# A change to a kernel

A Trainium2 kernel in Tile for eight cores. Each change is traced through the code before it is run; then its result is given, and at the end why.

## The inputs

From the reference program:

~~~python
kernel_name = 'mk_seq_preln_d1_jaxref_r8_60642f'
_drawn_inputs = setup_float32
def setup_float32(seed: int=0):
    np.random.seed(seed)
    _w = jnp.asarray
    def _L0_attn_setup():
        import jax, jax.numpy as jnp
        import numpy as np
        COSINE_SIM_SCALE = 8.0
        LN_EPS = 1e-05
        HEADS = 8
        def _l2norm(t, eps=1e-12):
            return t * jax.lax.rsqrt(jnp.sum(t * t, axis=-1, keepdims=True) + eps)
        key = jax.random.key(0)
        k1, k2, k3 = jax.random.split(key, 3)
        b, n, dim = (2, 256, 128)
        inner = 64
        return {'x': jax.random.normal(k1, (b, n, dim), dtype=jnp.float32), 'ln_w': jnp.ones((dim,), dtype=jnp.float32), 'ln_b': jnp.zeros((dim,), dtype=jnp.float32), 'w_qkv': jax.random.normal(k2, (dim, 3 * inner), dtype=jnp.float32) * 0.02, 'w_out': jax.random.normal(k3, (inner, dim), dtype=jnp.float32) * 0.02}
    _L0_attn_in = _L0_attn_setup()
    def _L0_ffn_setup():
        import jax, jax.numpy as jnp
        import numpy as np
        D, H, O, E, TOPK = (128, 512, 128, 8, 2)
        B, S = (4, 128)
        key = jax.random.key(0)
        ks = jax.random.split(key, 12)
        std = 0.02
        return {'hidden_states': jax.random.normal(ks[0], (B, S, D), dtype=jnp.float32), 'norm_weight': jnp.ones((D,), dtype=jnp.float32), 'router_w': jax.random.normal(ks[1], (E, D), dtype=jnp.float32) * std, 'sw1': jax.random.normal(ks[2], (D, H), dtype=jnp.float32) * (1.0 / np.sqrt(D)), 'sb1': jnp.zeros((H,), dtype=jnp.float32), 'sw2': jax.random.normal(ks[3], (H, O), dtype=jnp.float32) * (1.0 / np.sqrt(H)), 'sb2': jnp.zeros((O,), dtype=jnp.float32), 'ew1': jax.random.normal(ks[4], (E, D, H), dtype=jnp.float32) * (1.0 / np.sqrt(D)), 'eb1': jnp.zeros((E, H), dtype=jnp.float32), 'ew2': jax.random.normal(ks[5], (E, H, O), dtype=jnp.float32) * (1.0 / np.sqrt(H)), 'eb2': jnp.zeros((E, O), dtype=jnp.float32)}
    _L0_ffn_in = _L0_ffn_setup()
    _d = {'L0_attn_x': _L0_attn_in['x'], 'L0_attn_ln_w': _L0_attn_in['ln_w'], 'L0_attn_ln_b': _L0_attn_in['ln_b'], 'L0_attn_w_qkv': _L0_attn_in['w_qkv'], 'L0_attn_w_out': _L0_attn_in['w_out'], 'L0_ffn_norm_weight': _L0_ffn_in['norm_weight'], 'L0_ffn_router_w': _L0_ffn_in['router_w'], 'L0_ffn_sw1': _L0_ffn_in['sw1'], 'L0_ffn_sb1': _L0_ffn_in['sb1'], 'L0_ffn_sw2': _L0_ffn_in['sw2'], 'L0_ffn_sb2': _L0_ffn_in['sb2'], 'L0_ffn_ew1': _L0_ffn_in['ew1'], 'L0_ffn_eb1': _L0_ffn_in['eb1'], 'L0_ffn_ew2': _L0_ffn_in['ew2'], 'L0_ffn_eb2': _L0_ffn_in['eb2']}
    _x0 = _d['L0_attn_x']
    _d['L0_attn_x'] = jax.random.normal(jax.random.fold_in(jax.random.key(0), 1), (32, 256, 128), dtype=_x0.dtype)
    del _x0
    return _d
def setup_float32(seed=0):
    import zlib
    import numpy as np
    out = dict(_drawn_inputs(seed))
    spreads = {'L0_attn_ln_w': (1.0, 0.2),
     'L0_attn_ln_b': (0.0, 0.277),
     'L0_ffn_norm_weight': (1.0, 0.2),
     'L0_ffn_sb1': (0.0, 0.1),
     'L0_ffn_sb2': (0.0, 0.1),
     'L0_ffn_eb1': (0.0, 0.1),
     'L0_ffn_eb2': (0.0, 0.1)}
    factors = {}
    for name, (base, spread) in spreads.items():
        noise = np.random.default_rng([zlib.crc32(name.encode()), seed]).standard_normal(out[name].shape)
        drawn = base * np.exp(spread * noise) if base else spread * noise
        out[name] = jnp.asarray(drawn.astype(out[name].dtype))
    for name, factor in factors.items():
        out[name] = (out[name] * factor).astype(out[name].dtype)
    return out
def setup_inputs():
    return {k: jnp.asarray(v).astype(jnp.bfloat16) for k, v in setup_float32(0).items()}
~~~

## The kernel

This version passes the check below.

~~~python
from concourse import mybir
import concourse.bass as bass
from concourse.masks import make_identity
ACT = mybir.ActivationFunctionType
ALU = mybir.AluOpType
AX = mybir.AxisListType
F32 = mybir.dt.float32
BF = mybir.dt.bfloat16
LIMIT = 1.5
def input_shard_spec():
    return {"L0_attn_x": (("core_a", "core_b", "hbm"), None, None)}
class Buf:
    def __init__(self, make=None, ring=None):
        self.make, self.ring = make, ring
        self.writers, self.readers = [], []
        self.t = None
        self.before = None
class Op:
    __slots__ = ("ready", "opts", "deps", "bufs", "new", "prio", "lat", "start", "end", "eng", "fn", "order", "step", "user")
class Plan:
    def __init__(self):
        self.ops, self.free, self.ring_log, self.dma_free = [], {}, {}, 0.0
        self.slots = {}
    def op(self, opts, prio, r=(), w=(), after=(), lat=0.2, order=(), step=None):
        o = Op()
        o.opts, o.prio, o.lat, o.start, o.ready = opts, prio, lat, None, 0.0
        deps = set(after)
        o.new = []
        for b in r:
            deps.update(b.writers)
        for b in w:
            deps.update(b.readers)
            if not b.writers and b.make is not None:
                o.new.append(b)
        for b in r:
            b.readers.append(o)
        for b in w:
            b.writers.append(o)
        o.deps, o.bufs, o.order, o.step, o.user = deps, list(r) + list(w), list(order), step, (prio if prio >= 1000 else 0)
        self.ops.append(o)
        return o
    def run(self, t0, floor=None):
        todo, self.ops = self.ops, []
        for k in (floor or {}):
            self.free[k] = max(self.free.get(k, t0), floor[k])
        waiting = list(todo)
        order = []
        below = {o: 0.0 for o in todo}
        indeg, succ = {o: 0 for o in todo}, {o: [] for o in todo}
        for o in todo:
            for d in o.deps | set(o.order):
                if d in below:
                    succ[d].append(o)
                    indeg[o] += 1
        ready, topo = [o for o in todo if not indeg[o]], []
        while ready:
            o = ready.pop()
            topo.append(o)
            for n in succ[o]:
                indeg[n] -= 1
                if not indeg[n]:
                    ready.append(n)
        for o in reversed(topo):
            dur = min(d for _, d, _ in o.opts)
            for n in succ[o]:
                below[o] = max(below[o], below[n] + (o.step if o.step is not None and o in n.order else o.lat))
            below[o] += dur
            o.prio = -below[o] + o.user
        while waiting:
            cand = []
            for o in waiting:
                est = t0
                ok = all(d.start is not None for d in o.order)
                if not ok:
                    continue
                for d in o.deps:
                    if d.start is None:
                        ok = False
                        break
                    est = max(est, d.end + d.lat, d.ready)
                if not ok:
                    continue
                for b in o.new:
                    if b.ring is None:
                        continue
                    log = self.ring_log.setdefault(b.ring, [])
                    n = self.slots[b.ring]
                    if len(log) >= n:
                        for u in log[-n].writers + log[-n].readers:
                            if u.start is None:
                                ok = False
                                break
                            est = max(est, u.end + 0.2)
                    if not ok:
                        break
                if not ok:
                    continue
                best = None
                for eng, dur, fn in o.opts:
                    s = max([est] + [self.free.get(e, t0) for e in eng])
                    if best is None or s + dur < best[0] - 1e-9:
                        best = (s + dur, s, eng, dur, fn)
                cand.append((best, o))
            assert cand, "plan is stuck"
            first = min(cand, key=lambda c: (c[0][1], c[1].prio))
            (_, s0, e0, d0, _), _ = first
            pick = first
            for c in cand:
                if set(c[0][2]) & set(e0) and c[1].prio < pick[1].prio and c[0][1] <= s0 + 0.3 * d0:
                    pick = c
            (end, s, eng, dur, fn), o = pick
            o.start, o.end, o.eng, o.fn = s, end, eng, fn
            for e in eng:
                self.free[e] = end
            for b in o.new:
                if b.ring is not None:
                    self.ring_log[b.ring].append(b)
            waiting.remove(o)
            order.append(o)
            for b in o.new:
                b.t = b.make()
            fn()
        return max(o.end for o in order)
def kernel(tc, ins, outs):
    nc = tc.nc
    out = outs[0]
    x_d = ins["L0_attn_x"]
    P, D, H, E, NB = 128, 128, 512, 8, 4
    NE = E + 1
    EPS = 1e-5
    import contextlib
    with contextlib.ExitStack() as st:
        cp = st.enter_context(tc.sbuf_pool(name="const", bufs=1))
        hp = st.enter_context(tc.sbuf_pool(name="hid", bufs=5))
        fb = st.enter_context(tc.sbuf_pool(name="fall", bufs=2))
        dp = st.enter_context(tc.tile_pool(name="dram", bufs=NB, space=bass.MemoryType.DRAM))
        pools = {"s": (st.enter_context(tc.psum_pool(name="ps_s", bufs=2)), 2),
                 "a": (st.enter_context(tc.psum_pool(name="ps_a", bufs=2)), 2),
                 "h": (st.enter_context(tc.psum_pool(name="ps_h", bufs=3)), 3),
                 "y": (st.enter_context(tc.psum_pool(name="ps_y", bufs=1)), 1)}
        pl = Plan()
        for k, (_, n) in pools.items():
            pl.slots[k] = n
        pl.slots["hid"] = 5
        uid = [0]
        def sb(shape, dt, nm):
            uid[0] += 1
            nm = f"{nm}_{uid[0]}"
            return Buf(lambda: cp.tile(shape, dt, name=nm))
        def ps(shape, dt, nm, tag):
            pool = pools[tag][0]
            return Buf(lambda: pool.tile(shape, dt, name=nm, tag=tag), ring=tag)
        def mm(cols, n=1, ghz=1.95):
            return n * max(cols / ghz / 1e3, 0.03)
        x_sb = cp.tile([P, NB, 2, D], BF, name="x_sb")
        rowa = cp.tile([2, D], BF, name="rowa")
        rowb = cp.tile([1 + E, D], BF, name="rowb")
        wqkv = cp.tile([D, 192], BF, name="wqkv")
        w1r = cp.tile([D, NE, H], BF, name="w1r")
        w2 = cp.tile([P, NE, 4, D], BF, name="w2")
        wout = cp.tile([P, D], BF, name="wout")
        b2 = cp.tile([P, D], BF, name="b2")
        ident = cp.tile([P, P], BF, name="ident")
        X = [Buf() for _ in range(NB)]
        LNR, WQ, NWR, W1S, W2S, WO, B2, ID, KON, MASK, SEL = (Buf() for _ in range(11))
        W1R = [Buf() for _ in range(NE)]
        dma_t, hw_t, last_load = [0.0], [0.7], {}
        def load(eng, dst, src, us, w):
            hw_t[0] += 0.37
            start = max(dma_t[0], hw_t[0])
            dma_t[0] = start + us
            e = nc.sync if eng == "S" else nc.scalar
            def go():
                e.dma_start(out=dst, in_=src)
            o = pl.op([(eng, 0.37 if eng == "S" else 0.73, go)], 0, w=w, order=last_load.get(eng, ()))
            last_load[eng] = [o]
            o.ready = start + us + 0.95
            return o
        load("S", x_sb[:, 0, :, :], x_d[0, :, :].rearrange("(t p) d -> p t d", p=P), 0.37, [X[0]])
        load("A", rowa[0:1, :], ins["L0_attn_ln_w"][:].unsqueeze(0), 0.0, [LNR])
        load("A", rowa[1:2, :], ins["L0_attn_ln_b"][:].unsqueeze(0), 0.0, [LNR])
        pl.op([("A", 1.3, lambda: nc.scalar.preload_act_table_set("natural_log_exp_and_others"))], 0)
        load("S", x_sb[:, 1, :, :], x_d[1, :, :].rearrange("(t p) d -> p t d", p=P), 0.37, [X[1]])
        load("S", wqkv[:], ins["L0_attn_w_qkv"][:, :], 0.27, [WQ])
        for b in range(2, NB):
            load("S", x_sb[:, b, :, :], x_d[b, :, :].rearrange("(t p) d -> p t d", p=P), 0.37, [X[b]])
        load("S", rowb[E:E + 1, :], ins["L0_ffn_norm_weight"][:].unsqueeze(0), 0.0, [NWR])
        load("S", w1r[:, 0, :], ins["L0_ffn_sw1"][:, :], 0.37, [W1R[0]])
        load("S", rowb[0:E, :], ins["L0_ffn_router_w"][:, :], 0.0, [NWR])
        for e in range(0, E, 2):
            load("S", w1r[:, 1 + e:3 + e, :], ins["L0_ffn_ew1"][e:e + 2, :, :].rearrange("e d h -> d e h"), 0.8, W1R[1 + e:3 + e])
        ZW = Buf()
        def zero_pads():
            nc.gpsimd.memset(wout[:], 0.0)
            nc.gpsimd.memset(b2[:], 0.0)
        pl.op([("G", 0.35, lambda: make_identity(nc, ident[:]))], 0, w=[ID])
        pl.op([("G", 0.3, zero_pads)], 0, w=[ZW])
        o = load("S", wout[0:64, :], ins["L0_attn_w_out"][:, :], 0.1, [WO])
        o.deps.update(ZW.writers)
        load("S", w2[:, 0, :, :], ins["L0_ffn_sw2"][:, :].rearrange("(c p) o -> p c o", c=4), 0.73, [W2S])
        for e in range(0, E, 4):
            load("S", w2[:, 1 + e:5 + e, :, :].rearrange("p e c o -> p (e c) o"), ins["L0_ffn_ew2"][e:e + 4, :, :].rearrange("e (c p) o -> p (e c) o", c=4), 2.9, [W2S])
        o = load("S", b2[0:E, :], ins["L0_ffn_eb2"][:, :], 0.0, [B2])
        o.deps.update(ZW.writers)
        o = load("S", b2[E:E + 1, :], ins["L0_ffn_sb2"][:].unsqueeze(0), 0.0, [B2])
        o.deps.update(ZW.writers)
        epsc = cp.tile([P, 3], F32, name="epsc")
        id0 = cp.tile([P, 1], F32, name="id0")
        onesf = cp.tile([P, 1], F32, name="onesf")
        maskf = cp.tile([P, P], F32, name="maskf")
        sel = cp.tile([E, E, P], BF, name="sel")
        def consts():
            nc.gpsimd.memset(epsc[:, 0:1], EPS * EPS)
            nc.gpsimd.memset(epsc[:, 1:2], 1e-12)
            nc.gpsimd.memset(epsc[:, 2:3], 1e-8 * EPS)
            nc.gpsimd.memset(onesf[:], 1.0)
            nc.gpsimd.tensor_copy(out=id0[:], in_=ident[:, 0:1])
        pl.op([("G", 0.3, consts)], 0, w=[KON], r=[ID])
        qkp, vaug, combp, onp, p16, m16, vh = [], [], [], [], [], [], []
        for i in range(NB):
            qkp.append(cp.tile([P, 2, 2, 8, 32], BF, name=f"qkp{i}"))
            vaug.append(cp.tile([P, 2, 8, 9], BF, name=f"vaug{i}"))
            combp.append(cp.tile([P, 2, P], BF, name=f"combp{i}"))
            onp.append(cp.tile([P, 2, P], BF, name=f"onp{i}"))
            p16.append(cp.tile([P, 2, 16], F32, name=f"p16{i}"))
            m16.append(cp.tile([P, 2, 8], F32, name=f"m16{i}"))
            vh.append(cp.tile([P, 2, D], BF, name=f"vh{i}"))
        ZQ = [Buf() for _ in range(NB)]
        ZO = [Buf() for _ in range(NB)]
        def zero_q(eng, i):
            eng.memset(qkp[i][:], 0.0)
            eng.memset(qkp[i][:, :, 0, :, 8:9], -1.0)
            eng.memset(qkp[i][:, :, 1, :, 8:9], 1.0)
            eng.memset(vaug[i][:, :, :, 8:9], 1.0)
        def zero_o(i):
            nc.gpsimd.memset(onp[i][:], 0.0)
            nc.gpsimd.memset(p16[i][:], 0.0)
            nc.gpsimd.memset(m16[i][:], 0.0)
            nc.gpsimd.memset(vh[i][:, :, 0:1], 1.0)
            nc.gpsimd.memset(combp[i][:], 0.0)
            nc.gpsimd.memset(combp[i][:, :, E:E + 1], 1.0)
        def mask():
            nc.gpsimd.memset(maskf[:], 0.0)
            nc.gpsimd.affine_select(out=maskf[:], in_=maskf[:], pattern=[[-1, P]], compare_op=ALU.is_ge, fill=-1e30, base=0,
                                    channel_multiplier=1)
        for i in range(NB):
            if i < 3:
                pl.op([("D", 0.65, lambda i=i: zero_q(nc.vector, i))], 1, w=[ZQ[i]])
            else:
                pl.op([("G", 1.1, lambda i=i: zero_q(nc.gpsimd, i))], 1, w=[ZQ[i]])
        for i in range(NB):
            pl.op([("G", 0.75, lambda i=i: zero_o(i))], 22 + 16 * i, w=[ZO[i]])
        pl.op([("G", 0.5, mask)], 3, w=[MASK])
        pl.op([("G", 1.0, lambda: nc.gpsimd.tensor_copy(out=sel[:], in_=ident[0:E, 0:E].unsqueeze(2).to_broadcast([E, E, P])))],
              23, w=[SEL], r=[ID])
        lncol = cp.tile([P, 2], F32, name="lncol")
        nrcol = cp.tile([P, 1 + E], F32, name="nrcol")
        cT = cp.tile([P, P], BF, name="cT")
        cTf = cp.tile([P, P], F32, name="cTf")
        rhl = cp.tile([P, 2, E], BF, name="rhl")
        wor = cp.tile([P, 2, E], BF, name="wor")
        woT = cp.tile([P, P], BF, name="woT")
        w1 = cp.tile([D, NE, 4, P], BF, name="w1")
        LN, NR, CT, CTF, RHL, WOR, WOT = (Buf() for _ in range(7))
        W1, W1Z = [Buf() for _ in range(NE)], [Buf() for _ in range(NE)]
        v = ps([P, 2], BF, "lnps", "a")
        pl.op([("T", 0.1, lambda v=v: nc.tensor.transpose(v.t[:], rowa[:], ident[0:2, 0:2]))], 5, r=[LNR, ID], w=[v])
        pl.op([("D", 0.08, lambda v=v: nc.vector.tensor_copy(out=lncol[:], in_=v.t[:]))], 5, r=[v], w=[LN])
        v = ps([P, 10], BF, "nrps", "h")
        pl.op([("T", 0.1, lambda v=v: nc.tensor.transpose(v.t[:, 0:1 + E], rowb[:], ident[0:1 + E, 0:1 + E]))], 39, r=[NWR, ID], w=[v])
        pl.op([("D", 0.08, lambda v=v: nc.vector.tensor_copy(out=nrcol[:], in_=v.t[:, 0:1 + E]))], 39, r=[v], w=[NR])
        nwc = nrcol[:, E:E + 1]
        pl.op([("D", 0.16, lambda: nc.vector.tensor_scalar(cT[:], ident[:], id0[:], nwc, ALU.subtract, ALU.mult))], 39, r=[NR, KON, ID], w=[CT])
        def split(src, dst):
            nc.vector.tensor_scalar(dst[:, 0, :], src[:], -1.0, None, ALU.mult)
            nc.vector.scalar_tensor_tensor(dst[:, 1, :], src[:], -1.0, dst[:, 0, :], ALU.mult, ALU.subtract)
        def split_pos(src, dst):
            nc.vector.tensor_copy(out=dst[:, 0, :], in_=src[:])
            nc.vector.tensor_tensor(dst[:, 1, :], src[:], dst[:, 0, :], ALU.subtract)
        def router():
            pl.op([("D", 0.2, lambda: nc.vector.tensor_scalar(cTf[:], ident[:], -1.0 / D, nwc, ALU.add, ALU.mult))], 36, r=[NR], w=[CTF])
            v = ps([P, E], F32, "rC_ps", "h")
            pl.op([("T", 0.3, lambda v=v: nc.tensor.matmul(v.t[:], cTf[:], nrcol[:, 0:E], start=True, stop=True))], 36, r=[CTF], w=[v])
            pl.op([("D", 0.4, lambda v=v: split(v.t, rhl))], 36, r=[v], w=[RHL])
            v = ps([P, P], BF, "woT_ps", "h")
            pl.op([("T", 0.1, lambda v=v: nc.tensor.transpose(v.t[:], wout[:], ident[:]))], 36, r=[WO, ID], w=[v])
            pl.op([("D", 0.15, lambda v=v: nc.vector.tensor_copy(out=woT[:], in_=v.t[:]))], 36, r=[v], w=[WOT])
            v = ps([P, E], F32, "wor_ps", "h")
            def wor_mm(v):
                nc.tensor.matmul(v.t[:], woT[:], rhl[:, 0, :], start=True, stop=False)
                nc.tensor.matmul(v.t[:], woT[:], rhl[:, 1, :], start=False, stop=True)
            pl.op([("T", 0.3, lambda v=v: wor_mm(v))], 36, r=[WOT, RHL], w=[v])
            pl.op([("D", 0.4, lambda v=v: split_pos(v.t, wor))], 36, r=[v], w=[WOR])
        def prep(e, prio):
            v = ps([P, H], F32, "w1ps", "h")
            def go():
                nc.tensor.matmul(v.t[:], cT[:], w1r[:, e, :], start=True, stop=True)
            pl.op([("T", 0.45, go)], prio, r=[CT, W1R[e]], w=[v])
            pl.op([("A", 0.48, lambda: nc.scalar.copy(w1[:, e, :, :], v.t[:].rearrange("d (c p) -> d c p", c=4)))],
                  prio, r=[v], w=[W1Z[e]])
        def biases():
            pl.op([("S", 0.37, lambda: nc.sync.dma_start(out=w1[0:1, 0, :, :].rearrange("o c p -> o (c p)"),
                                                        in_=ins["L0_ffn_sb1"][:].unsqueeze(0)))], 41, r=[W1Z[0]], w=[W1[0]], lat=2.1)
            pl.op([("S", 0.37, lambda: nc.sync.dma_start(out=w1[0:1, 1:NE, :, :].rearrange("o e c p -> o (e c p)"),
                                                        in_=ins["L0_ffn_eb1"][:, :].rearrange("e h -> (e h)").unsqueeze(0)))],
                  41, r=W1Z[1:], w=W1[1:], lat=2.1)
        ssa = cp.tile([P, NB, 32], F32, name="ssa")
        rka = cp.tile([P, NB, 32], F32, name="rka")
        every = cp.tile([P, NB + 1, 8, 2 * D], BF, name="every")
        QK = [Buf() for _ in range(NB)]
        VA = [Buf() for _ in range(NB)]
        RK = [Buf() for _ in range(NB)]
        XRT = [sb([P, 256], BF, "xrT") for _ in range(NB)]
        def attn1(b, pr):
            mv, rs1, xn, xT, sq = sb([P, 2, 2], F32, "mv"), sb([P, 2], F32, "rs1"), sb([P, 2, D], BF, "xn"), \
                sb([P, 2, P], BF, "xT"), sb([P, 2, P], F32, "sq")
            st6 = cp.tile([P, 2, 6], F32, name=f"st6_{b}")
            S6 = [Buf(), Buf()]
            for t in range(2):
                pl.op([("D", 0.2, lambda t=t: nc.vector.bn_stats(st6[:, t, :], x_sb[:, b, t, :]))], pr, r=[X[b]], w=[S6[t]], lat=0.13)
            for t in range(2):
                pl.op([("D", 0.08, lambda t=t: nc.vector.bn_aggr(mv.t[:, t, :], st6[:, t, :]))], pr, r=[S6[t]], w=[mv])
            LNV = sb([P, 2], F32, "lnv")
            pl.op([("A", 0.19, lambda: nc.scalar.activation(LNV.t[:], mv.t[:, :, 1], ACT.Ln, bias=epsc[:, 0:1], scale=1.0 + EPS))],
                  pr, r=[mv, KON], w=[LNV])
            pl.op([("A", 0.1, lambda: nc.scalar.activation(rs1.t[:], LNV.t[:], ACT.Exp, scale=-0.5))], pr, r=[LNV], w=[rs1])
            XN = [Buf(), Buf()]
            xn.writers = []
            for t in range(2):
                def go(eng, t=t):
                    eng.tensor_scalar(xn.t[:, t, :], x_sb[:, b, t, :], mv.t[:, t, 0:1], rs1.t[:, t:t + 1], ALU.subtract, ALU.mult)
                pl.op([("D", 0.22, lambda go=go: go(nc.vector)), ("G", 0.76, lambda go=go: go(nc.gpsimd))], pr, r=[rs1], w=[xn])
            tag = "a" if b < 2 else "h"
            xps = ps([P, 2, P], BF, "xT_ps", tag)
            def tr():
                for t in range(2):
                    nc.tensor.transpose(xps.t[:, t, :], xn.t[:, t, :], ident[:])
            pl.op([("T", 0.22, tr)], pr, r=[xn, ID], w=[xps])
            pl.op([("A", 0.45, lambda: nc.scalar.activation(xT.t[:], xps.t[:], ACT.Identity, bias=lncol[:, 1:2], scale=lncol[:, 0:1])),
                   ("D", 0.32, lambda: nc.vector.tensor_scalar(xT.t[:], xps.t[:], lncol[:, 0:1], lncol[:, 1:2], ALU.mult, ALU.add))],
                  pr, r=[xps, LN], w=[xT])
            qps = ps([P, 2, 192], F32, "qkv_ps", tag)
            def proj():
                for t in range(2):
                    nc.tensor.matmul(qps.t[:, t, :], xT.t[:, t, :], wqkv[:], start=True, stop=True)
            pl.op([("T", 0.32, proj)], pr, r=[xT, WQ], w=[qps])
            pl.op([("A", 0.26, lambda: nc.scalar.activation(sq.t[:], qps.t[:, :, 0:128], ACT.Square))], pr, r=[qps], w=[sq])
            pl.op([("D", 0.34, lambda: nc.vector.tensor_reduce(ssa[:, b, :], sq.t[:].rearrange("p t (g d) -> p (t g) d", d=8),
                                                              AX.X, ALU.add))], pr, r=[sq], w=[RK[b]])
            SS = Buf()
            SS.writers = list(RK[b].writers)
            LK = sb([P, 32], F32, "lk")
            pl.op([("A", 0.21, lambda: nc.scalar.activation(LK.t[:], ssa[:, b, :], ACT.Ln, bias=epsc[:, 1:2]))], pr, r=[SS, KON], w=[LK])
            pl.op([("A", 0.12, lambda: nc.scalar.activation(rka[:, b, :], LK.t[:], ACT.Exp, scale=-0.5))], pr, r=[LK], w=[RK[b]])
            pl.op([("A", 0.16, lambda: nc.scalar.copy(vaug[b][:, :, :, 0:8], qps.t[:, :, 128:192].rearrange("p t (h d) -> p t h d", d=8)))],
                  pr + 0.5, r=[qps, ZQ[b]], w=[VA[b]])
            for t in range(2):
                pl.op([("D", 0.2, lambda t=t: nc.vector.tensor_tensor(
                    qkp[b][:, t, :, :, 0:8].rearrange("p q h d -> p (q h) d"),
                    qps.t[:, t, 0:128].rearrange("p (g d) -> p g d", d=8),
                    rka[:, b, t * 16:(t + 1) * 16].unsqueeze(2).to_broadcast([P, 16, 8]), ALU.mult))], pr, r=[qps, RK[b], ZQ[b]], w=[QK[b]])
        def rawx(b, pr):
            v = ps([P, 2, P], BF, "xr_ps", "h")
            def tr():
                for t in range(2):
                    nc.tensor.transpose(v.t[:, t, :], x_sb[:, b, t, :], ident[:])
            pl.op([("T", 0.22, tr)], pr, r=[X[b], ID], w=[v], order=QK[max(b, 1)].writers)
            pl.op([("A", 0.27, lambda: nc.scalar.copy(XRT[b].t[:], v.t[:].rearrange("p t f -> p (t f)"))),
                   ("D", 0.2, lambda: nc.vector.tensor_copy(out=XRT[b].t[:], in_=v.t[:].rearrange("p t f -> p (t f)")))],
                  pr, r=[v], w=[XRT[b]])
        def qk_transposes(b, dst):
            for g in range(2):
                for q in range(2):
                    for t in range(2):
                        nc.tensor.transpose(dst[:, q, g, t * 128:(t + 1) * 128],
                                            qkp[b][:, t, q, g * 4:(g + 1) * 4, :].rearrange("p h d -> p (h d)"), ident[:])
        def row_max(batches):
            for b in batches:
                qT_ps = pools["y"][0].tile([P, 2, 2, 256], BF, name="qTm_ps", tag="y")
                qk_transposes(b, qT_ps)
                qT = fb.tile([P, 2, 2, 256], BF, name="qTm")
                nc.vector.tensor_copy(out=qT[:], in_=qT_ps[:])
                for t in range(2):
                    for r in range(4):
                        sm = pools["y"][0].tile([P, 2, 256], F32, name="sm", tag="y")
                        for g in range(2):
                            nc.tensor.matmul(sm[:, g, 0:128 * (t + 1)], qT[32 * r:32 * r + 32, 0, g, t * 128:(t + 1) * 128],
                                             qT[32 * r:32 * r + 32, 1, g, 0:128 * (t + 1)],
                                             start=True, stop=True, tile_position=(32 * r, 0))
                        sx = fb.tile([P, 2, 256], F32, name="sx")
                        if t:
                            nc.vector.tensor_copy(out=sx[:, :, 0:128], in_=sm[:, :, 0:128])
                        nc.vector.tensor_tensor(sx[:, :, t * 128:(t + 1) * 128], sm[:, :, t * 128:(t + 1) * 128],
                                                maskf[:].unsqueeze(1).to_broadcast([P, 2, 128]), ALU.add)
                        m = fb.tile([P, 2], F32, name="mx")
                        nc.vector.tensor_reduce(m[:], sx[:, :, 0:128 * (t + 1)], AX.X, ALU.max)
                        for g in range(2):
                            nc.vector.tensor_scalar(qkp[b][:, t, 0, 4 * g + r, 8:9], m[:, g:g + 1], -1.0, -1.0, ALU.mult, ALU.add)
        def check(batches, pr):
            n, b0 = len(batches), batches[0]
            okc, ok1 = cp.tile([P, n], F32, name=f"okc{b0}"), cp.tile([P, n], F32, name=f"ok1{b0}")
            flag = cp.tile([1, 1], mybir.dt.int32, name=f"flag{b0}")
            OK, OK1, FL = Buf(), Buf(), Buf()
            def either(dur, go):
                return [("D", dur, lambda: go(nc.vector)), ("G", dur + 0.11, lambda: go(nc.gpsimd))]
            for i, b in enumerate(batches):
                n2, n3 = sb([P, 32], F32, "n2"), sb([P, 32], F32, "n3")
                pl.op(either(0.1, lambda e, b=b, n2=n2: e.tensor_tensor(n2.t[:], ssa[:, b, :], rka[:, b, :], ALU.mult)), pr, r=[RK[b]], w=[n2])
                pl.op(either(0.1, lambda e, b=b, n2=n2, n3=n3: e.tensor_tensor(n3.t[:], n2.t[:], rka[:, b, :], ALU.mult)),
                      pr, r=[RK[b], n2], w=[n3])
                pl.op([("D", 0.1, lambda i=i, n3=n3: nc.vector.tensor_reduce(okc[:, i:i + 1], n3.t[:], AX.X, ALU.max))], pr, r=[n3], w=[OK], lat=0.13)
            pl.op([("D", 0.07, lambda: nc.vector.tensor_scalar(ok1[:], okc[:], LIMIT, None, ALU.is_le))], pr, r=[OK], w=[OK1])
            v = ps([1, 1], F32, "cnt_ps", "h")
            def count():
                for i in range(n):
                    nc.tensor.matmul(v.t[:], ok1[:, i:i + 1], onesf[:], start=(i == 0), stop=(i == n - 1))
            pl.op([("T", 0.06 * n, count)], pr, r=[OK1, KON], w=[v])
            pl.op([("D", 0.08, lambda: nc.vector.tensor_copy(out=flag[:], in_=v.t[:]))], pr, r=[v], w=[FL], lat=0.1)
            def branch():
                ok = nc.values_load(flag[0:1, 0:1], engines=[mybir.EngineType.PE, mybir.EngineType.DVE], min_val=0, max_val=n * P)
                with tc.If(ok < n * P):
                    row_max(batches)
            pl.op([("TD", 1.1, branch)], pr, r=[FL, MASK, ID] + [QK[b] for b in batches], w=[SAFE[b] for b in batches])
        SAFE = [Buf() for _ in range(NB)]
        S = [dict() for _ in range(NB)]
        def attn2(b, pr):
            s = S[b]
            qps = ps([P, 2, 2, 256], BF, "qT_ps", "a")
            qT = sb([P, 2, 2, 256], BF, "qT")
            pl.op([("T", 0.6, lambda: qk_transposes(b, qps.t))], pr, r=[QK[b], SAFE[b], ID], w=[qps])
            for q in range(2):
                pl.op([("D", 0.33, lambda q=q: nc.vector.tensor_copy(out=qT.t[:, q, :, :], in_=qps.t[:, q, :, :])),
                       ("A", 0.48, lambda q=q: nc.scalar.copy(qT.t[:, q, :, :], qps.t[:, q, :, :]))], pr, r=[qps], w=[qT])
            pT0 = cp.tile([P, 4, 2, 256], BF, name=f"pT0_{b}")
            pT1 = cp.tile([P, 4, 2, 128], BF, name=f"pT1_{b}")
            P0, P1 = [Buf(), Buf()], [Buf(), Buf()]
            M0, M1 = [Buf(), Buf()], [Buf(), Buf()]
            for r in range(4):
                v = ps([P, 2, 256], F32, "s0", "s")
                def sc(r=r, v=v):
                    for g in range(2):
                        nc.tensor.matmul(v.t[:, g, :], qT.t[32 * r:32 * r + 32, 1, g, 0:128], qT.t[32 * r:32 * r + 32, 0, g, :],
                                         start=True, stop=True, tile_position=(32 * r, 0))
                pl.op([("T", 0.35, sc)], pr, r=[qT], w=[v])
                pl.op([("A", 0.48, lambda r=r, v=v: nc.scalar.activation(pT0[:, r, :, :], v.t[:], ACT.Exp, scale=8.0))], pr, r=[v], w=[P0[r // 2]])
                if r % 2:
                    def am(r=r):
                        nc.gpsimd.affine_select(out=pT0[:, r - 1:r + 1, :, 0:128], in_=pT0[:, r - 1:r + 1, :, 0:128],
                                                pattern=[[0, 4], [1, 128]], compare_op=ALU.is_ge, fill=0.0, base=0, channel_multiplier=-1)
                    pl.op([("G", 0.58, am)], pr, r=[P0[r // 2]], w=[M0[r // 2]])
            for r in range(4):
                v = ps([P, 2, 128], F32, "s1", "s")
                def sc1(r=r, v=v):
                    for g in range(2):
                        nc.tensor.matmul(v.t[:, g, :], qT.t[32 * r:32 * r + 32, 1, g, 128:256], qT.t[32 * r:32 * r + 32, 0, g, 128:256],
                                         start=True, stop=True, tile_position=(32 * r, 0))
                pl.op([("T", 0.25, sc1)], pr, r=[qT], w=[v])
                pl.op([("A", 0.26, lambda r=r, v=v: nc.scalar.activation(pT1[:, r, :, :], v.t[:], ACT.Exp, scale=8.0))], pr, r=[v], w=[P1[r // 2]])
                if r % 2:
                    def am1(r=r):
                        nc.gpsimd.affine_select(out=pT1[:, r - 1:r + 1, :, :], in_=pT1[:, r - 1:r + 1, :, :], pattern=[[0, 4], [1, 128]],
                                                compare_op=ALU.is_ge, fill=0.0, base=0, channel_multiplier=-1)
                    pl.op([("G", 0.58, am1)], pr, r=[P1[r // 2]], w=[M1[r // 2]])
            ops_ = ps([P, 2, 8, 9], F32, "o_ps", "a")
            def av():
                for r in range(4):
                    for g in range(2):
                        h = g * 4 + r
                        nc.tensor.matmul(ops_.t[:, 0, h, :], pT0[:, r, g, 0:128], vaug[b][:, 0, h, :], start=True, stop=True)
                        nc.tensor.matmul(ops_.t[:, 1, h, :], pT0[:, r, g, 128:256], vaug[b][:, 0, h, :], start=True, stop=False)
                        nc.tensor.matmul(ops_.t[:, 1, h, :], pT1[:, r, g, :], vaug[b][:, 1, h, :], start=False, stop=True)
            pl.op([("T", 0.75, av)], pr, r=M0 + M1 + [VA[b]], w=[ops_])
            rec = sb([P, 2, 8], F32, "rec")
            ON, oT = Buf(), sb([P, 2, P], BF, "oT")
            pl.op([("D", 0.17, lambda: nc.vector.reciprocal(rec.t[:], ops_.t[:, :, :, 8]))], pr, r=[ops_], w=[rec])
            pl.op([("D", 0.2, lambda: nc.vector.tensor_tensor(
                onp[b][:, :, 0:64].rearrange("p t (h d) -> p t h d", d=8), ops_.t[:, :, :, 0:8],
                rec.t[:].unsqueeze(3).to_broadcast([P, 2, 8, 8]), ALU.mult))], pr, r=[ops_, rec, ZO[b]], w=[ON])
            tps = ps([P, 2, P], BF, "oT_ps", "a")
            def tr():
                for t in range(2):
                    nc.tensor.transpose(tps.t[:, t, :], onp[b][:, t, :], ident[:])
            pl.op([("T", 0.2, tr)], pr, r=[ON, ID], w=[tps])
            pl.op([("D", 0.2, lambda: nc.vector.tensor_copy(out=oT.t[:], in_=tps.t[:])),
                   ("A", 0.27, lambda: nc.scalar.copy(oT.t[:], tps.t[:]))], pr, r=[tps], w=[oT])
            prj = ps([P, 2, D], F32, "pr", "a")
            def proj():
                for t in range(2):
                    nc.tensor.matmul(prj.t[:, t, :], oT.t[:, t, :], wout[:], start=True, stop=True)
            pl.op([("T", 0.2, proj)], pr, r=[oT, WO], w=[prj])
            x1 = sb([P, 2, D], F32, "x1")
            s["x1"] = x1
            pl.op([("D", 0.34, lambda: nc.vector.tensor_tensor(x1.t[:], prj.t[:], x_sb[:, b, :, :], ALU.add))], pr, r=[prj, X[b]], w=[x1])
            lg = ps([P, 2, E], F32, "lg", "a")
            def logits():
                for t in range(2):
                    xr, ot = XRT[b].t[:, t * 128:(t + 1) * 128], oT.t[:, t, :]
                    nc.tensor.matmul(lg.t[:, t, :], xr, rhl[:, 0, :], start=True, stop=False)
                    nc.tensor.matmul(lg.t[:, t, :], xr, rhl[:, 1, :], start=False, stop=False)
                    nc.tensor.matmul(lg.t[:, t, :], ot, wor[:, 0, :], start=False, stop=False)
                    nc.tensor.matmul(lg.t[:, t, :], ot, wor[:, 1, :], start=False, stop=True)
            pl.op([("T", 0.3, logits)], pr + 0.5, r=[oT, XRT[b], RHL, WOR], w=[lg])
            st6, mv = cp.tile([P, 2, 6], F32, name=f"st6b_{b}"), sb([P, 2, 2], F32, "mvb")
            S6 = [Buf(), Buf()]
            for t in range(2):
                pl.op([("D", 0.2, lambda t=t: nc.vector.bn_stats(st6[:, t, :], x1.t[:, t, :]))], pr, r=[x1], w=[S6[t]], lat=0.13)
            for t in range(2):
                pl.op([("D", 0.08, lambda t=t: nc.vector.bn_aggr(mv.t[:, t, :], st6[:, t, :]))], pr, r=[S6[t]], w=[mv])
            ln2, rs2 = sb([P, 2], F32, "ln2"), sb([P, 2], F32, "rs2")
            pl.op([("A", 0.19, lambda: nc.scalar.activation(ln2.t[:], mv.t[:, :, 1], ACT.Ln, bias=epsc[:, 2:3], scale=1.0 + 1e-8))],
                  pr, r=[mv, KON], w=[ln2], lat=0.13)
            pl.op([("A", 0.1, lambda: nc.scalar.activation(rs2.t[:], ln2.t[:], ACT.Exp, scale=-0.5))], pr, r=[ln2], w=[rs2])
            VH = Buf()
            for t in range(2):
                pl.op([("D", 0.26, lambda t=t: nc.vector.tensor_scalar(vh[b][:, t, 1:D], x1.t[:, t, 1:D], mv.t[:, t, 0:1], rs2.t[:, t:t + 1],
                                                                      ALU.subtract, ALU.mult))], pr, r=[x1, mv, rs2, ZO[b]], w=[VH])
            vT = sb([P, 256], BF, "vT")
            s["vT"] = vT
            vps = ps([P, 2, P], BF, "vT_ps", "a")
            def trv():
                for t in range(2):
                    nc.tensor.transpose(vps.t[:, t, :], vh[b][:, t, :], ident[:])
            pl.op([("T", 0.2, trv)], pr, r=[VH, ID], w=[vps])
            pl.op([("D", 0.2, lambda: nc.vector.tensor_copy(out=vT.t[:], in_=vps.t[:].rearrange("p t f -> p (t f)"))),
                   ("A", 0.27, lambda: nc.scalar.copy(vT.t[:], vps.t[:].rearrange("p t f -> p (t f)")))], pr, r=[vps], w=[vT])
            ex, ex1, p = sb([P, 2, E], F32, "ex"), sb([P, 2, E], F32, "ex1"), p16[b]
            for t in range(2):
                pl.op([("A", 0.08, lambda t=t: nc.scalar.activation(ex.t[:, t, :], lg.t[:, t, :], ACT.Exp, scale=rs2.t[:, t:t + 1]))],
                      pr, r=[lg, rs2], w=[ex])
            PV, top, M2, rest, den, den1, se, CB = Buf(), sb([P, 2, 8], F32, "top"), Buf(), sb([P, 2, 16], F32, "rest"), \
                sb([P, 2], F32, "den"), sb([P, 2], F32, "den1"), sb([P, 2, E], F32, "se"), Buf()
            pl.op([("D", 0.08, lambda: nc.vector.tensor_scalar(ex1.t[:], ex.t[:], 1.0, None, ALU.add))], pr, r=[ex], w=[ex1], lat=0.13)
            pl.op([("D", 0.17, lambda: nc.vector.reciprocal(p[:, :, 0:E], ex1.t[:]))], pr, r=[ex1, ZO[b]], w=[PV], lat=0.13)
            for t in range(2):
                pl.op([("D", 0.08, lambda t=t: nc.vector.max(top.t[:, t, :], p[:, t, 0:E]))], pr, r=[PV], w=[top], lat=0.13)
            pl.op([("D", 0.07, lambda: nc.vector.tensor_copy(out=m16[b][:, :, 0:2], in_=top.t[:, :, 0:2]))], pr, r=[top], w=[M2], lat=0.13)
            pl.op([("D", 0.07, lambda: nc.vector.scalar_tensor_tensor(den.t[:], top.t[:, :, 0], 1e-6, top.t[:, :, 1], ALU.add, ALU.add))],
                  pr, r=[top], w=[den], lat=0.13)
            for t in range(2):
                pl.op([("D", 0.09, lambda t=t: nc.vector.match_replace(rest.t[:, t, :], m16[b][:, t, :], p[:, t, :], 0.0))],
                      pr, r=[M2, PV], w=[rest], lat=0.13)
            pl.op([("D", 0.08, lambda: nc.vector.reciprocal(den1.t[:], den.t[:]))], pr, r=[den], w=[den1], lat=0.13)
            pl.op([("D", 0.09, lambda: nc.vector.tensor_tensor(se.t[:], p[:, :, 0:E], rest.t[:, :, 0:E], ALU.subtract))],
                  pr, r=[rest, PV], w=[se], lat=0.13)
            pl.op([("D", 0.09, lambda: nc.vector.tensor_tensor(combp[b][:, :, 0:E], se.t[:], den1.t[:].unsqueeze(2).to_broadcast([P, 2, E]),
                                                              ALU.mult))], pr, r=[se, den1, ZO[b]], w=[CB])
            cps = ps([P, 2, P], BF, "cT_ps", "a")
            def trc():
                for t in range(2):
                    nc.tensor.transpose(cps.t[:, t, :], combp[b][:, t, :], ident[:])
            pl.op([("T", 0.2, trc)], pr, r=[CB, ID], w=[cps])
            combT = sb([P, 256], BF, "combT")
            s["combT"] = combT
            pl.op([("D", 0.2, lambda: nc.vector.tensor_copy(out=combT.t[:], in_=cps.t[:].rearrange("p t f -> p (t f)"))),
                   ("A", 0.27, lambda: nc.scalar.copy(combT.t[:], cps.t[:].rearrange("p t f -> p (t f)")))], pr, r=[cps], w=[combT])
            xe = cp.tile([P, E, 256], BF, name=f"xe_{b}")
            XE = [Buf() for _ in range(E // 2)]
            s["xe"], s["XE"] = xe, XE
            if b == 0:
                for i in range(E // 2):
                    v = ps([P, 2, 256], F32, "cb_ps", "h")
                    def bc(i=i, v=v):
                        for k in range(2):
                            nc.tensor.matmul(v.t[:, k, :], sel[:, 2 * i + k, :], combT.t[0:E, :], start=True, stop=True)
                    pl.op([("T", 0.3, bc)], pr, r=[combT, SEL], w=[v])
                    pl.op([("D", 0.6, lambda i=i, v=v: nc.vector.tensor_tensor(
                        xe[:, 2 * i:2 * i + 2, :], v.t[:], vT.t[:].unsqueeze(1).to_broadcast([P, 2, 256]), ALU.mult))], pr, r=[v, vT], w=[XE[i]])
                return
            CD, CBT = Buf(lambda: dp.tile([E, 256], BF, name="cd")), sb([P, E, 256], BF, "cB")
            pl.op([("S", 0.4, lambda: nc.sync.dma_start(out=CD.t[:, :], in_=combT.t[0:E, :]))], pr, r=[combT], w=[CD], lat=2.0)
            pl.op([("S", 0.4, lambda: nc.sync.dma_start(out=CBT.t[:].rearrange("p e f -> p (e f)"),
                                                        in_=CD.t[:, :].rearrange("e f -> (e f)").partition_broadcast(P)))],
                  pr, r=[CD], w=[CBT], lat=3.6)
            for i in range(E // 2):
                def mul(eng, i=i):
                    eng.tensor_tensor(xe[:, 2 * i:2 * i + 2, :], CBT.t[:, 2 * i:2 * i + 2, :],
                                      vT.t[:].unsqueeze(1).to_broadcast([P, 2, 256]), ALU.mult)
                pl.op([("D", 0.35, lambda mul=mul: mul(nc.vector)), ("G", 1.12, lambda mul=mul: mul(nc.gpsimd))], pr, r=[CBT, vT], w=[XE[i]])
        chain = []
        def ffn(b, t0, nt, slot, pr):
            s = S[b]
            ntok = nt * 128
            per = 512 // ntok
            lo = t0 * 128
            y = ps([P, nt, D], F32, "y", "y")
            steps = [(e, c) for e in range(NE) for c in range(0, 4, per)]
            pend = []
            firstop = []
            def layer2(n, h):
                e, c = steps[n]
                def go():
                    for k in range(per):
                        for t in range(nt):
                            nc.tensor.matmul(y.t[:, t, :], h.t[:, k, t * 128:(t + 1) * 128], w2[:, e, c + k, :],
                                             start=(n == 0 and k == 0 and t == 0), stop=False, skip_group_check=True)
                o = pl.op([("T", mm(128, 4), go)], pr + 0.1 + 0.01 * n, r=[h, W2S], w=[y], after=firstop)
                if not firstop:
                    firstop.append(o)
            for n, (e, c) in enumerate(steps):
                hps = ps([P, per, ntok], F32, "hps", "h")
                h = Buf(lambda: hp.tile([P, per, ntok], BF, name="h", tag="h"), ring="hid")
                def l1(e=e, c=c, hps=hps):
                    rhs = s["vT"].t[:, lo:lo + ntok] if e == 0 else s["xe"][:, e - 1, lo:lo + ntok]
                    for k in range(per):
                        nc.tensor.matmul(hps.t[:, k, :], w1[:, e, c + k, :], rhs, start=True, stop=True)
                src = s["vT"] if e == 0 else s["XE"][(e - 1) // 2]
                chain[:] = [pl.op([("T", mm(512), l1)], pr + 0.01 * n, r=[src, W1[e]], w=[hps], order=chain, step=0.26)]
                pl.op([("A", 0.48, lambda h=h, hps=hps: nc.scalar.activation(h.t[:], hps.t[:], ACT.Relu)),
                       ("D", 0.6, lambda h=h, hps=hps: nc.vector.tensor_scalar(h.t[:], hps.t[:], 0.0, None, ALU.max))],
                      pr + 0.01 * n, r=[hps], w=[h])
                pend.append((n, h))
                if len(pend) > 2:
                    layer2(*pend.pop(0))
            for q in pend:
                layer2(*q)
            def bias():
                for t in range(nt):
                    nc.tensor.matmul(y.t[:, t, :], s["combT"].t[:, lo + t * 128:lo + (t + 1) * 128], b2[:], start=False, stop=True,
                                     skip_group_check=True)
            pl.op([("T", mm(128, nt), bias)], pr + 0.3, r=[s["combT"], B2], w=[y], after=list(y.writers))
            mine = sb([P, nt, D], BF, "mine")
            pl.op([("D", 0.07 + 0.135 * nt, lambda: nc.vector.tensor_tensor(mine.t[:], y.t[:], s["x1"].t[:, t0:t0 + nt, :], ALU.add))],
                  pr - 50, r=[y, s["x1"]], w=[mine])
            GOT = Buf()
            dst = every[:, slot, :, 0:nt * D]
            pl.op([("G", 0.2, lambda: box["cc"].remote_dma_broadcast_einops(
                dst, mine.t[:].rearrange("p t d -> p (t d)"), remote_sem=box["cc"].sems[slot], repeat="R p f -> S p R f"))],
                pr - 50, r=[mine], w=[GOT], lat=4.0)
            pl.op([("G", 0.05, lambda: box["cc"].wait_inc(box["cc"].sems[slot], 16, acquire=[dst]))], 1000 + slot, r=[GOT], w=[GOT],
                  after=GOT.writers)
            for t in range(nt):
                def store(t=t):
                    nc.sync.dma_start(out=out[:, :, :].rearrange("(r b) (t p) d -> b t p r d", b=NB, p=P)[b, t0 + t, :, :, :],
                                      in_=every[:, slot, :, t * D:(t + 1) * D])
                pl.op([("S", 0.4, store)], 1000, r=[GOT])
        box = {}
        for b in range(NB):
            attn1(b, 10 if b == 0 else 30 + b)
        for b in range(NB):
            rawx(b, 37 + 0.1 * b)
        check([0], 12)
        check([1, 2, 3], 35)
        router()
        for e in range(NE):
            prep(e, 40 + 0.1 * e)
        biases()
        for b in range(NB):
            attn2(b, 20 if b == 0 else 100 + 10 * b)
        for b in range(NB - 1):
            ffn(b, 0, 2, b, 200 + 10 * b)
        ffn(NB - 1, 0, 1, NB - 1, 230)
        ffn(NB - 1, 1, 1, NB, 240)
        with tc.collective(replica_groups=[list(range(8))], shared_outs=[every[:]], sems=NB + 1) as cc:
            box["cc"] = cc
            with tc.manual_schedule():
                t = pl.run(0.0)
        print("plan", t)
~~~

## The check

Each version is built for the chip and then run in the instruction-level simulator with its race detector on. The run must end, and the outputs must be finite and agree with the reference within bounds. A version can fail by a data race, a semaphore race, a deadlock, NaN or inf, wrong values, a read of memory that it has not written, or a refusal by the build. The simulator fills memory that was never written with NaN and refuses most reads of bytes that still belong to an earlier tile. Tile gives a tile its slot at its first write; tiles of one tag take their slots in the order in which the code first writes them, while other ready work may be reordered; a deadlock over slots is found when the kernel is built.

## Change 1, to the kernel above

~~~diff
--- before.py
+++ after.py
@@ -7,6 +7,7 @@
 F32 = mybir.dt.float32
 BF = mybir.dt.bfloat16
 LIMIT = 1.5
+FILL = 0.85
 def input_shard_spec():
     return {"L0_attn_x": (("core_a", "core_b", "hbm"), None, None)}
 class Buf:
@@ -16,16 +17,16 @@
         self.t = None
         self.before = None
 class Op:
-    __slots__ = ("ready", "opts", "deps", "bufs", "new", "prio", "lat", "start", "end", "eng", "fn", "order", "step", "user")
+    __slots__ = ("ready", "opts", "deps", "bufs", "new", "prio", "lat", "start", "end", "eng", "fn", "order", "cold", "step", "user")
 class Plan:
     def __init__(self):
         self.ops, self.free, self.ring_log, self.dma_free = [], {}, {}, 0.0
-        self.slots = {}
+        self.slots, self.idle = {}, None
     def op(self, opts, prio, r=(), w=(), after=(), lat=0.2, order=(), step=None):
         o = Op()
         o.opts, o.prio, o.lat, o.start, o.ready = opts, prio, lat, None, 0.0
         deps = set(after)
-        o.new = []
+        o.new, o.cold = [], False
         for b in r:
             deps.update(b.writers)
         for b in w:
@@ -109,6 +110,15 @@
                 if set(c[0][2]) & set(e0) and c[1].prio < pick[1].prio and c[0][1] <= s0 + 0.3 * d0:
                     pick = c
             (end, s, eng, dur, fn), o = pick
+            if "T" in eng and self.idle is not None and not o.cold:
+                t, n = self.free.get("T", t0), 0
+                while t + self.idle[0] <= s - 0.1 and n < 12:
+                    t += self.idle[0]
+                    n += 1
+                for _ in range(int(n * FILL + 0.5)):
+                    self.idle[1]()
+            elif o.cold:
+                self.idle = None
             o.start, o.end, o.eng, o.fn = s, end, eng, fn
             for e in eng:
                 self.free[e] = end
@@ -594,6 +604,7 @@
                             nc.tensor.matmul(y.t[:, t, :], h.t[:, k, t * 128:(t + 1) * 128], w2[:, e, c + k, :],
                                              start=(n == 0 and k == 0 and t == 0), stop=False, skip_group_check=True)
                 o = pl.op([("T", mm(128, 4), go)], pr + 0.1 + 0.01 * n, r=[h, W2S], w=[y], after=firstop)
+                o.cold = True
                 if not firstop:
                     firstop.append(o)
             for n, (e, c) in enumerate(steps):
@@ -650,6 +661,14 @@
             ffn(b, 0, 2, b, 200 + 10 * b)
         ffn(NB - 1, 0, 1, NB - 1, 230)
         ffn(NB - 1, 1, 1, NB, 240)
+        warm = cp.tile([P, H], BF, name="warm")
+        scratch = []
+        def keep_warm():
+            if not scratch:
+                nc.vector.memset(warm[:], 0.0)
+                scratch.append(pools["y"][0].tile([P, H], F32, name="scratch", tag="y"))
+            nc.tensor.matmul(scratch[0][:], warm[:, 0:P], warm[:], start=True, stop=True)
+        pl.idle = (0.27, keep_warm)
         with tc.collective(replica_groups=[list(range(8))], shared_outs=[every[:]], sems=NB + 1) as cc:
             box["cc"] = cc
             with tc.manual_schedule():
~~~

### Trace

1. The hunks in order.
 - `FILL = 0.85`: a new Python constant.
 - `Op.__slots__` gains `cold`, and `Plan.op` sets it to False. `Plan.idle` starts as None.
 - `Plan.run`: before an operation using "T", the gap on PE is cut into 0.27 us pieces, at most 12, and `self.idle[1]()` is called for about 85% of them. The first cold operation sets `idle` to None.
 - `ffn.layer2`: each second-layer operation is marked cold.
 - Before the collective: SBUF tile `warm` [128, 512] BF, a list `scratch`, and `keep_warm`, which on its first call memsets `warm` on DVE and makes `scratch` in PSUM pool "y", tag "y". Every call issues one PE matmul into it.

2. Slots and the Python path. `cold` is in `__slots__` and is set for every operation in `op()`, so `o.cold` exists whenever it is read. `layer2` overwrites it after `pl.op` returns and before `pl.run`. `keep_warm` is a closure defined before `pl.run(0.0)`. No attribute or name is missing.

3. Operands of the filler. `warm[:, 0:P]` is a [128, 128] stationary operand and `warm[:]` a [128, 512] moving operand, both bf16 in SBUF. The output is [128, 512] fp32, 2048 bytes per partition, exactly one bank. The PSUM page of the Trainium skill allows 512 fp32 columns in one matmul output. Pool banks remain 2+2+3+1 = 8. `warm` adds 1024 bytes per partition, small growth. The operands are legal.

4. Is `warm` read before it is written? The first call has an empty `scratch`, so the memset covers all 512 columns before the first matmul. It is a tracked tile, so the DVE to PE dependency is recorded. All later calls only read it. Zero times zero gives zero, and nobody reads `scratch`. No NaN can arise here.

5. Do fillers damage an open accumulation? Filler matmuls use `start=True`, which clears bits over their own bank only. Score, projection and expert tiles are in other live tiles and hence other banks. The plan calls fillers between complete operation functions. An open group in `y` exists only after a layer2 operation, and the first one is cold and sets `idle` to None. This closes for the y accumulators.

6. Where is the first filler? The two row loads, on the Act queue, come after the x load in `hw_t`. `hw_t` runs 0.7, 1.07, 1.44, 1.81, and the second row load has `o.ready` = 1.81 + 0 + 0.95 = 2.76. The layer-norm transpose on PE reads LNR, so it starts near 2.76 with T free at 0. Steps of 0.27 fit up to 2.66: n = 9. `int(9 * 0.85 + 0.5)` = int(8.15) = 8 fillers. Other early PE work needs `xn`, which follows x's 2.39 by two statistics, Ln, Exp and a normalisation, so it is later still. `scratch` therefore gets the single slot of tag "y" before every other PE instruction.

7. Who else uses tag "y"? The ffn `y` tiles do, and so does `row_max`: `qT_ps = pools["y"][0].tile([P, 2, 2, 256], BF, name="qTm_ps", tag="y")` and `sm = pools["y"][0].tile([P, 2, 256], F32, name="sm", tag="y")`. These come directly from the pool and do not pass through the Plan's ring log. They are traced inside `with tc.If(ok < n * P)`, so they are built whatever the runtime value of `ok`. Pool "y" has `bufs=1`.

8. Does `scratch` end before `row_max` needs the slot? For batch 0, `branch` is a "TD" operation with `cold` False, so fillers may even be placed directly ahead of it. `idle` is still set then: the first layer2 of ffn 0 needs h, which needs `vT` or `xe`, which need `attn2(0)`, whose `qk_transposes` reads `SAFE[0]`, written by `branch`. So the first cold operation is necessarily after branch 0.

9. Are there fillers after branch 0 and before the first cold operation? A gap of 0.37 us is enough: n = 1 gives int(1.35) = 1. In between stand attn2(0)'s qT copies (0.33 + 0.33 with 0.2 latencies), exponentials of 0.48 each on Act with two "s" slots against 0.35 of PE work, the masks of 0.58, and the serial statistics and router chain. The first-layer preparation also waits for weight DMAs, and each piece needs an Act copy of 0.48 for 0.45 of PE work through three "h" slots. Other batches can cover part of this, but covering every gap above 0.37 us over that long span is implausible. At least one later filler writes `scratch[0]`, because the list keeps the same tile for all calls.

10. The resulting order on PE under `tc.manual_schedule()`: fillers F1..F8 into `scratch`; later the If block with `qTm_ps` transposes; later further fillers into the same `scratch`; finally the cold layer2 into `y`. A tile's slot is released after all its accessors. `qTm_ps`, at its first write, needs the only slot of tag "y", so it waits for the release of `scratch`. That release depends on the fillers placed after the If on the same PE stream. The If is one discrete unit and the manual order places those fillers behind it. The wait cannot be satisfied: block waits for later filler, later filler stands behind block.

11. Does the limit test rescue it because `ok` equals `n * P` on these inputs? The slot cycle is found while building, where both paths exist. The runtime branch does not matter. Could another slot serve? Only one exists for the tag, and the other seven banks belong to other pools.

12. The end of `scratch` against ffn `y`: after the first cold operation no filler is issued, so this handover alone would be orderly. The second branch, for batches 1 to 3, has the same problem if fillers follow it. A race is not the first result, since Tile orders the slot rather than sharing it.

13. Forecast weighed. Operands, initialisation and accumulation bits hold. The decisive place is the bufs=1 tag "y" held by one long-lived `scratch` across `branch`, whose `row_max` allocates from that tag. The build would be expected to find a slot deadlock. The residual doubt is whether any filler truly follows the branch, which the gaps in step 9 make very likely.

Verdict before the run: it deadlocks (chance of passing: 8 in 100).

### Result

The version deadlocked.

~~~text
concourse.bass_interp.DeadlockException: Deadlock detected!
Tile qTm_ps_435 (needed by I-434, BassTileConditionalBlock from kernel.py::431) is waiting for a slot of tag 'y' of pool 'ps_y' (bufs=1); all of that tag's slots are held by scratch_251.
If the tiles on a line above must be live at the same time, raise bufs= for their tag or give some of them another tag.
Core 0, ins I-529, InstTensorReduce from kernel.py::358 deadlocked waiting for instruction I-434, BassTileConditionalBlock from kernel.py::431 to start in instruction I-529
Core 0, ins I-531, InstMatmult from kernel.py::296 deadlocked waiting for instruction I-434, BassTileConditionalBlock from kernel.py::431 to start in instruction I-531
Core 0, ins I-535, InstMatmult from kernel.py::385 deadlocked waiting for instruction I-462, InstTensorScalarPtr from kernel.py::408 to complete in instruction I-535
Core 0, ins I-535, InstMatmult from kernel.py::385 deadlocked waiting for instruction I-471, InstTensorScalarPtr from kernel.py::408 to complete in instruction I-535
Core 0, ins I-535, InstMatmult from kernel.py::385 deadlocked waiting for instruction I-531, InstMatmult from kernel.py::296 to start in instruction I-535
Core 0, ins I-536, InstMatmult from kernel.py::385 deadloc
~~~

## Trying a fix

Step 10 found this cycle: `qTm_ps_435` in conditional I-434 waits for the only `ps_y` slot, held by `scratch_251`, whose later fillers stand behind I-434. Each burst needs its own tile, ended before the branch; a separate bank is unavailable because all eight are allocated.

~~~diff
--- before.py
+++ after.py
@@ -116,6 +116,6 @@
                     t += self.idle[0]
                     n += 1
-                for _ in range(int(n * FILL + 0.5)):
-                    self.idle[1]()
+                if n:
+                    self.idle[1](int(n * FILL + 0.5))
             elif o.cold:
                 self.idle = None
@@ -663,10 +663,12 @@
         ffn(NB - 1, 1, 1, NB, 240)
         warm = cp.tile([P, H], BF, name="warm")
-        scratch = []
-        def keep_warm():
-            if not scratch:
+        zeroed = []
+        def keep_warm(count):
+            if not zeroed:
                 nc.vector.memset(warm[:], 0.0)
-                scratch.append(pools["y"][0].tile([P, H], F32, name="scratch", tag="y"))
-            nc.tensor.matmul(scratch[0][:], warm[:, 0:P], warm[:], start=True, stop=True)
+                zeroed.append(True)
+            scratch = pools["y"][0].tile([P, H], F32, name="scratch", tag="y")
+            for _ in range(count):
+                nc.tensor.matmul(scratch[:], warm[:, 0:P], warm[:], start=True, stop=True)
         pl.idle = (0.27, keep_warm)
         with tc.collective(replica_groups=[list(range(8))], shared_outs=[every[:]], sems=NB + 1) as cc:
~~~

Every scratch tile now has its last matmul before the next operation, so its release never depends on work behind a branch. A later burst waits only for earlier tiles of the tag. Fillers stop before the first ffn `y` write, whose `start=True` clears the bank's bits. Bank and SBUF totals stay the same. The remaining risk is more slot handovers around the conditionals, or a fault the deadlock hid; neither outweighs the ordered tile lifetimes. Chance of passing: 88 in 100.

The patched version passed the check.

The pass confirms that tiles ending with their burst break the cycle, and the patched version was not run on a chip. The patch cures the fault and keeps every filler, at the price of a slot handover between bursts. "Each burst needs its own tile" is too strong: a new tile is needed only after a branch, so `branch` could also be the place to mend. The hunks were not tested separately.

## Why change 1 failed

A tile's slot is free only after all its accessors, so with `bufs=1` no access of the old tile may itself have to wait for the next tile's first write. Here the later fillers had to, because the manual schedule put them behind the conditional block on PE. The rule comes from the message and the release-after-all-accessors behaviour. Before the change, tag "y" held only `row_max` tiles and the ffn `y` tiles, with no accumulator open across a branch.

On a chip. The build stops while the instructions are being ordered, so no program exists and nothing reaches a chip.

The trace in hindsight. Steps 7 to 10 decided it and hold. Recounted: the row load is ready at 1.81 + 0.95 = 2.76, nine pieces of 0.27 fit below 2.66, and int(8.15) gives 8 fillers; the banks sum to 2 + 2 + 3 + 1 = 8. Step 9 rested on an estimate, calling full cover of the gaps "implausible" without running the plan. The deadlock settles that doubt in favour of fillers behind the block, and the pass with shorter tile lifetimes agrees.

To carry over. When filler work is added with a tile kept across calls, check every other allocation of its pool tag, those inside conditional blocks included. With `bufs=1`, no access of the kept tile may depend on the next tile's first write, whether through data or through a place behind it in a fixed order on the same engine.
